# A change to a kernel

A Trainium2 kernel in Tile. Each change is traced through the code before it is run; then its result is given, and at the end why.

## The inputs

The reference program's inputs, by name, type and shape:

~~~text
x: float32 [3125, 128]
src: int32 [100000]
dst: int32 [100000]
edge_type_8: int32 [100000]
L0_gnn_W1: float32 [128, 128]
L0_gnn_b1: float32 [128]
L0_gnn_g1: float32 [128]
L0_gnn_beta1: float32 [128]
L0_gnn_W2: float32 [128, 128]
L0_gnn_b2: float32 [128]
L0_gnn_g2: float32 [128]
L0_gnn_beta2: float32 [128]
L0_gnn_W3: float32 [128, 128]
L0_gnn_b3: float32 [128]
L0_gnn_g3: float32 [128]
L0_gnn_beta3: float32 [128]
L1_gnn_W: float32 [128, 128]
L1_gnn_b: float32 [128]
L2_gnn_eps: float32 [1]
L2_gnn_W1: float32 [128, 128]
L2_gnn_b1: float32 [128]
L2_gnn_g1: float32 [128]
L2_gnn_beta1: float32 [128]
L2_gnn_W2: float32 [128, 128]
L2_gnn_b2: float32 [128]
L2_gnn_g2: float32 [128]
L2_gnn_beta2: float32 [128]
L3_gnn_W1: float32 [8, 128, 256]
L3_gnn_root1: float32 [128, 256]
L3_gnn_b1: float32 [256]
L3_gnn_W2: float32 [8, 256, 128]
L3_gnn_root2: float32 [256, 128]
L3_gnn_b2: float32 [128]
~~~

## The kernel

This version passes the check below. Parts that the changes do not touch are left out, as marked.

~~~python
from contextlib import ExitStack
import concourse.bass as bass
import concourse.tile as tile
from concourse import mybir
from concourse.masks import make_identity
from concourse._compat import with_exitstack
F32 = mybir.dt.float32
BF = mybir.dt.bfloat16
I32 = mybir.dt.int32
F32R = mybir.dt.float32r
U8 = mybir.dt.uint8
U16 = mybir.dt.uint16
# ... lines 13 to 16 left out
DRAM = bass.MemoryType.DRAM
WAIT = mybir.DependencyInfo(mybir.DependencyClass.Sync, mybir.DependencyReason.DATA)
P = 128
D = 128
N = 3125
NB = 25
NP = NB * P
R = 8
RM = 6
# ... lines 26 to 35 left out
SPAN = ((0, 13), (13, 25))
HMAX = 13
def cols(m0, nb):
    return slice(m0 * P, (m0 + nb) * P)
def bcast(ap, n):
    return bass.AP(tensor=ap.tensor, offset=ap.offset, ap=[[0, P], [1, n]])
CH = ((0, 4), (4, 3), (7, 4), (11, 3), (14, 4), (18, 3), (21, 4))
SB = 13
NC2 = 2 * SB
SL = 64
HL = 49 * 64
ND = 14
NG = NB - ND
GT = [34] * (NG - 1) + [15]
GM = 34
GW = 24
PU = 16
def first(t):
    return min(max(4 * t - 8, 0), P - GW)
@with_exitstack
def listed(ctx: ExitStack, tc: tile.TileContext, p: dict, out: bass.AP, bad):
    nc = tc.nc
    const = ctx.enter_context(tc.tile_pool(name="f_const", bufs=1))
    small = ctx.enter_context(tc.tile_pool(name="f_small", bufs=2))
    dram = ctx.enter_context(tc.tile_pool(name="f_dram", bufs=1, space=DRAM))
    ident = const.tile([P, P], F32, name="ident")
    make_identity(nc, ident)
    identb = const.tile([P, P], BF, name="identb")
    nc.vector.tensor_copy(identb, ident)
    onesb = const.tile([P, 1], BF, name="onesb")
    nc.vector.memset(onesb, 1.0)
    ones = const.tile([P, P], F32, name="ones")
    nc.vector.memset(ones, 1.0)
    eps_ln = const.tile([P, 1], F32, name="eps_ln")
    nc.vector.memset(eps_ln, EPS)
    def column(name, n=1):
        t = const.tile([P, n], F32, name=f"c_{name}")
        with nc.allow_non_contiguous_dma(reason="a bias"):
            nc.scalar.dma_start(t, p[name].rearrange("(n p) -> p n", p=P))
        return t
    pk = dram.tile([E + GM * P, 1], I32, name="pk")
# ... lines 77 to 83 stand in the diff
    ht_d = dram.tile([R * NP, 3 * D], BF, name="ht_d")
    xa = const.tile([P, NB, D], F32, name="xa")
    iota2 = const.tile([P, R * NB, 2], BF, name="iota2")
    nc.gpsimd.iota(iota2, pattern=[[1, R * NB], [0, 2]], base=1, channel_multiplier=0,
                   allow_small_or_imprecise_dtypes=True)
    gkey = const.tile([P, NG, GM], BF, name="gkey")
    gsrc = [const.tile([P, NG, GM], I32, name=f"gsrc{i}") for i in range(2)]
    def normalise(y, v, nb, shared=False):
        st = small.tile([P, 4, 6], F32, name="st")
        mv = small.tile([P, 4, 2], F32, name="mv")
        for i in range(nb):
            nc.vector.bn_stats(st[:, i, :], v[:, i, :])
            nc.vector.bn_aggr(mv[:, i, :], st[:, i, :])
        rs = small.tile([P, 4], F32, name="rs")
        nc.scalar.activation(rs[:, :nb], mv[:, :nb, 1], AF.Sqrt, bias=eps_ln, scale=1.0)
        nc.vector.reciprocal(rs[:, :nb], rs[:, :nb])
        if shared:
            ng = small.tile([P, 4], F32, name="ng")
            nc.vector.scalar_tensor_tensor(ng[:, :nb], mv[:, :nb, 0], -1.0, rs[:, :nb],
                                           op0=OP.mult, op1=OP.mult)
        for i in range(nb):
            if shared and i % 2 == 0:
                nc.scalar.activation(y[:, i, :], v[:, i, :], AF.Identity, bias=ng[:, i : i + 1],
                                     scale=rs[:, i : i + 1])
                continue
            nc.vector.tensor_scalar(
                y[:, i, :], v[:, i, :], mv[:, i, 0:1], rs[:, i : i + 1],
                op0=OP.subtract, op1=OP.mult,
            )
    def over_rows(row, n):
# ... lines 114 to 116 left out
    with tc.tile_pool(name="f_bg", bufs=1) as bg, tc.tile_pool(
        name="f_ps", bufs=1, space=PSUM
    ) as psum:
        up = bg.tile([P, 1], F32, name="up")
        nc.vector.memset(up[:SL], 1.0)
        nc.vector.memset(up[SL:], 256.0)
        kT = bg.tile([P, SB, 3, P], BF, name="kT")
        kq = bg.tile([P, SB, P], BF, name="kq")
        begin = bg.tile([P, SB, 2], F32, name="begin")
        def one_hot(o, key, b, u, width, of=None):
            j0 = (b % 2) * 64 + u * PU
            k = kT[:, b // 2, key, j0 : j0 + PU].rearrange("p (j i) -> p j i", i=2)
# ... lines 129 to 132 left out
        with tc.tile_pool(name="f_t1", bufs=1) as t1:
            ei = [t1.tile([EP, ET], I32, name=f"e_{n}") for n in ("dst", "src", "edge_type_8")]
            for t, name in zip(ei, ("dst", "src", "edge_type_8")):
# ... lines 136 to 140 left out
            nc.gpsimd.iota(nid, pattern=[[2 * P, SB], [1, 2]], base=0, channel_multiplier=2,
# ... lines 142 to 158 left out
            nc.scalar.copy(smb, t[:, :500])
# ... lines 160 to 169 left out
            def search(s):
# ... lines 171 to 174 left out
                own = slice(2 * s, 2 * s + 2)
# ... lines 176 to 189 left out
            def keys(s):
                own = slice(2 * s, 2 * s + 2)
# ... lines 192 to 207 left out
                for k, src in ((kb[:, 0, :], f[0]), (kb[:, 1, :], f[1]), (kq[:, s, :], qf)):
                    nc.vector.scalar_tensor_tensor(
                        k.rearrange("p (h t) -> p h t", h=2), src, 1.0, v, op0=OP.add, op1=OP.mult
                    )
                t = psum.tile([P, 1024], BF, name="mi", tag="mi", bufs=2)
                for i, k in enumerate((kb[:, 0, :], kb[:, 1, :], kq[:, s, :])):
                    nc.tensor.transpose(t[:, cols(i, 1)], k, identb)
                nc.scalar.copy(kT[:, s], t[:, : 3 * P].rearrange("p (k c) -> p k c", k=3))
            row = [psum.tile([P, 512], F32, name="acc", tag="acc", bufs=2) for _ in range(2)]
            indp = t1.tile([P, NB, 4], F32, name="indp")
            def total(b):
                at = t1.tile([P, NB, P], BF, name="at", bufs=2)
                for u in range(64 // PU):
# ... lines 221 to 228 left out
                    nc.scalar.copy(
# ... lines 230 to 235 left out
                for i, (m0, nb) in enumerate(((0, 7), (7, 6), (13, 6), (19, 6))):
# ... lines 237 to 250 left out
            for s in range(SB):
                if s + 2 < SB:
                    search(s + 2)
                if s + 1 < SB:
# ... lines 255 to 259 left out
            for g in range(2):
# ... lines 261 to 263 left out
                for i in range(4 * g, min(7, 4 * g + 4)):
                    q, w = 32 * (i % 4), min(512, NP - 512 * i)
                    nc.scalar.copy(rs[q : q + 1, :w], row[g][q : q + 1, :w])
                for c in range(4):
                    nc.tensor.transpose(t[:, cols(c, 1)], rs[:, cols(c, 1)], ident)
# ... lines 269 to 278 left out
            at0 = t1.tile([P, 2, SB], F32, name="at0")
            for i in range(2):
                nc.vector.tensor_scalar(at0[:, i], fine.rearrange("p (s h) -> p s h", h=2)[:, :, 0],
                                        ident[:, 64 * i : 64 * i + 1], None, op0=OP.mult)
            t = psum.tile([P, 512], F32, name="mi", tag="mi", bufs=2)
            nc.tensor.matmul(t[:, :NC2], ones, at0.rearrange("p i s -> p (i s)"), start=True, stop=True)
            nc.scalar.copy(begin, t[:, :NC2].rearrange("p (i s) -> p s i", i=2))
# ... lines 286 to 290 left out
        def relations():
            cnt = bg.tile([P, NC2, R + 1], F32, name="cnt")
            nc.vector.memset(cnt[:, :, R], 0.0)
            for r in range(R):
                ge = bg.tile([P, SB * P], BF, name="ge")
# ... lines 296 to 298 left out
            inv = bg.tile([P, SB, 2, R], F32, name="inv")
            c4 = cnt.rearrange("p (s h) r -> p s h r", h=2)
            nc.vector.tensor_sub(inv, c4[:, :, :, :R], c4[:, :, :, 1:])
            nc.vector.tensor_scalar(inv, inv, 1.0, None, op0=OP.max)
            nc.vector.reciprocal(inv, inv)
            it = bg.tile([R * SB, P, 2], F32, name="it")
            for h in range(2):
                t = psum.tile([P, 512], F32, name="mi", tag="mi", bufs=2)
                iv = bg.tile([P, R, SB], F32, name="iv", bufs=1)
                nc.vector.tensor_copy(iv, inv[:, :, h].rearrange("p s r -> p r s"))
                nc.tensor.transpose(t[: R * SB, :P], iv.rearrange("p r s -> p (r s)"), ident)
                nc.scalar.copy(it[:, :, h], t[: R * SB, :P])
            nc.gpsimd.dma_start(inv_d[:], it.rearrange("p c h -> p (c h)"))
            nc.gpsimd.dma_start(inv_n.rearrange("(s p h) r -> p s (h r)", p=P, h=2),
                                inv.rearrange("p s h r -> p s (h r)"))
            yield
            lines = bg.tile([P, 1], F32, name="lines")
            nc.gpsimd.iota(lines, pattern=[[0, 1]], base=0, channel_multiplier=P,
                           allow_small_or_imprecise_dtypes=True)
            gi = bg.tile([P, SB, 2], I32, name="gi")
            nc.vector.tensor_scalar(gi, begin, lines, None, op0=OP.add)
            ge, gd = [bg.tile([GM, NG, P], I32, name=n, tag="rb", bufs=2) for n in ("gedge", "gdst")]
            for g in range(NG):
                b = ND + g
# ... lines 323 to 333 left out
            gd = bg.tile([P, NG, GM], F32, name="gd")
            gt = bg.tile([P, NG, GM], I32, name="gt")
            for o, a in ((gd, gf[0]), (gt, gf[1])):
                t = psum.tile([P, 512], F32, name="mi", tag="mi", bufs=2)
                for g in range(NG):
                    nc.tensor.transpose(t[:, g * GM : (g + 1) * GM], a[:, g, :], ident[:GM, :GM])
                nc.scalar.copy(o, t[:, : NG * GM].rearrange("p (g t) -> p g t", t=GM))
                yield
            gy = bg.tile([P, NG, GM], I32, name="gy")
# ... lines 343 to 346 left out
            gw = bg.tile([P, NG, GM], F32, name="gw")
            gb = bg.tile([P, NG, GM], F32, name="gb")
            nc.gpsimd.iota(gw, pattern=[[0, NG], [4, GM]], base=-8, channel_multiplier=0,
                           allow_small_or_imprecise_dtypes=True)
            nc.gpsimd.iota(gb, pattern=[[P, NG], [0, GM]], base=ND * P, channel_multiplier=0,
                           allow_small_or_imprecise_dtypes=True)
            nc.vector.tensor_scalar(gw, gw, 0.0, float(P - GW), op0=OP.max, op1=OP.min)
            nc.vector.tensor_add(gw, gw, gb)
            nc.vector.tensor_sub(gd, gd, gw)
            nc.vector.tensor_scalar(gw, gd, 0.0, None, op0=OP.is_ge)
            nc.vector.scalar_tensor_tensor(gw, gd, float(GW), gw, op0=OP.is_lt, op1=OP.mult)
            nc.vector.scalar_tensor_tensor(gd, gd, float(R), gy, op0=OP.mult, op1=OP.add)
            nc.vector.scalar_tensor_tensor(gkey, gd, 1.0, gw, op0=OP.add, op1=OP.mult)
            nc.vector.memset(gw[:, NG - 1, GT[-1] :], 0.0)
            gs = bg.tile([P, 1], F32, name="gs")
            nc.vector.tensor_reduce(gs, gw, axis=AX.XY, op=OP.add)
            t = psum.tile([P, 512], F32, name="mi", tag="mi", bufs=2)
            nc.tensor.matmul(t[:, :1], ones, gs, start=True, stop=True)
            nc.vector.tensor_add(gs, t[:, :1], begin[:, ND // 2, ND % 2 : ND % 2 + 1])
            bad2 = bg.tile([P, 1], I32, name="bad2")
            nc.vector.tensor_scalar(bad2, gs, float(E), None, op0=OP.not_equal)
            nc.vector.tensor_tensor(bad, bad, bad2, op=OP.max)
            yield
            def hots(b, u):
                lo = bg.tile([P, PU // 2, P, 2], BF, name="rlo", bufs=2)
                one_hot(lo, 0, b, u, P)
                flat = lo.rearrange("p a c i -> p (a c i)")
                nc.vector.tensor_scalar(flat, flat, up, None, op0=OP.mult)
                hq = bg.tile([P, PU // 2, R * NB, 2], BF, name="rhq", bufs=2)
                one_hot(hq, 2, b, u, R * NB)
                return lo, hq
            units = [(b, u) for b in range(ND) for u in range(64 // PU)]
            nxt = hots(*units[0])
            rb = None
            n = 0
            for i, (b, u) in enumerate(units):
                lo, hq = nxt
# ... lines 384 to 390 stand in the diff
                        j = v * 4 + k
# ... lines 392 to 398 stand in the diff
                        nc.scalar.copy(o, src)
                    else:
                        nc.vector.tensor_copy(o, src)
                    if v == 1:
                        yield
# ... lines 404 to 411 stand in the diff
        with tc.tile_pool(name="f_nd", bufs=1) as nd:
            nc.vector.memset(xa[:, NB - 1, :], 0.0)
            nc.scalar.dma_start(
                xa[:, : NB - 1, :], p["x"][: (NB - 1) * P].rearrange("(b p) d -> p b d", p=P)
            )
            nc.scalar.dma_start(xa[: N - (NB - 1) * P, NB - 1, :], p["x"][(NB - 1) * P :])
            def square(name):
                t = nd.tile([D, D], F32, name=f"w_{name}")
                nc.scalar.dma_start(t, p[name])
                return t
            def row(name):
                t = nd.tile([P, D], F32, name=f"r_{name}")
                nc.scalar.dma_start(t, bcast(p[name], D))
                return t
            w0 = [square(f"L0_gnn_W{i}") for i in (1, 2, 3)]
            r0 = [[row(f"L0_gnn_{n}{i}") for n in ("b", "g", "beta")] for i in (1, 2, 3)]
            wl = square("L1_gnn_W")
            bl = row("L1_gnn_b")
            def split(pieces, m0, nb, v):
                a, b, c = [t[:, m0 : m0 + nb, :] for t in pieces]
                nc.scalar.copy(a, v)
                e = nd.tile([P, 4, D], F32, name="e", bufs=2)[:, :nb, :]
                nc.vector.tensor_sub(e, v, a)
                nc.scalar.copy(b, e)
                nc.vector.tensor_sub(c, e, b)
            def parts():
                t = nd.tile([P, 3, NB, D], BF, name="parts", bufs=2)
                return [t[:, i] for i in range(3)]
            def load_a(k0, m0, nb):
                m = nd.tile([P, 5 * 512], BF, name="m", bufs=6)
# ... lines 442 to 453 left out
            def fill(rate):
                ahead[0] += rate
                while ahead[0] >= 1.0:
                    next(work, None)
                    ahead[0] -= 1.0
            def product(pieces, load, done, rate, more=None):
                for m0, nb in CH:
                    acc = psum.tile([P, 512], F32, name="acc", tag="acc", bufs=2)
                    o = acc[:, : nb * P]
                    for k0 in range(0, NB, 5):
                        m = load(k0, m0, nb)
                        for k in range(k0, k0 + 5):
                            for i, x in enumerate(pieces):
# ... lines 467 to 469 left out
                        fill(rate)
# ... lines 471 to 473 left out
            def evicted(acc, nb):
                pt = nd.tile([P, 512], F32, name="pt", bufs=2)
                nc.scalar.copy(pt[:, : nb * P], acc[:, : nb * P])
# ... lines 477 to 483 left out
            for m0, nb in CH:
# ... lines 485 to 488 left out
            for layer in range(3):
                nxt = parts()
                def done(m0, nb, acc, layer=layer, nxt=nxt):
# ... lines 492 to 503 left out
                    xs = xa[:, m0 : m0 + nb, :]
# ... lines 505 to 510 left out
                    else:
                        nc.vector.scalar_tensor_tensor(vs, vs, 0.0, xs, op0=OP.max, op1=OP.add)
                        normalise(xs, v, nb)
                        split(nxt, m0, nb, xs)
# ... lines 515 to 518 left out
            nc.tensor.transpose(t[:, :P], wl, ident)
            nc.scalar.copy(wt, t[:, :P])
            nxt = parts()
            def done1(m0, nb, acc, nxt=nxt):
# ... lines 523 to 529 left out
                xs = xa[:, m0 : m0 + nb, :]
                nc.vector.tensor_add(v[:, :nb, :], v[:, :nb, :], xs)
                normalise(xs, v, nb)
                split(nxt, m0, nb, xs)
# ... lines 534 to 537 left out
            nc.scalar.dma_start(eps_c, bcast(p["L2_gnn_eps"], 1))
            nc.vector.tensor_scalar(eps_i, ident, eps_c, None, op0=OP.mult)
# ... lines 540 to 542 left out
            def linear(y, i, src, m0, nb):
                o = psum.tile([P, 512], F32, name="mi", tag="mi", bufs=2)
                nc.tensor.matmul(o[:, : nb * P], w2[i], src, start=True, stop=True)
# ... lines 546 to 552 left out
            def batchnorm_relu(y, i):
                _, g, beta = c2[i]
                ends = [(a, min(a + 512, N)) for a in range(0, N, 512)]
                st = small.tile([P, len(ends), 6], F32, name="bst")
                for j, (a, b) in enumerate(ends):
                    nc.vector.bn_stats(st[:, j, :], y[:, a:b])
                mv = small.tile([P, 2], F32, name="bmv")
                nc.vector.bn_aggr(mv, st)
                s = small.tile([P, 2], F32, name="bsc")
                nc.scalar.activation(s[:, 0:1], mv[:, 1:2], AF.Sqrt, bias=eps_ln, scale=1.0)
                nc.vector.reciprocal(s[:, 0:1], s[:, 0:1])
                nc.vector.tensor_mul(s[:, 0:1], s[:, 0:1], g)
                nc.vector.tensor_mul(s[:, 1:2], mv[:, 0:1], s[:, 0:1])
                nc.vector.tensor_sub(s[:, 1:2], beta, s[:, 1:2])
                for m0, nb in CH:
                    c = cols(m0, nb)
                    nc.scalar.activation(y[:, c], y[:, c], AF.Relu, bias=s[:, 1:2], scale=s[:, 0:1])
            product(cur, load_t, done2, 1.3, own)
            for _ in work:
                pass
            batchnorm_relu(y1, 0)
            y2 = nd.tile([P, NP], F32, name="y2", tag="parts", bufs=2)
            for m0, nb in CH:
                linear(y2, 1, y1[:, cols(m0, nb)], m0, nb)
            batchnorm_relu(y2, 1)
            for m0, nb in CH:
                t = psum.tile([P, 512], F32, name="bld", tag="bld", bufs=2)
                for i in range(nb):
                    o = t[:, cols(i, 1)]
                    nc.tensor.matmul(o, y2[:, cols(m0 + i, 1)], ident, start=True, stop=False)
                    nc.tensor.matmul(o, ident, xa[:, m0 + i, :], start=False, stop=True)
# ... lines 584 to 590 stand in the diff
        root2 = rp.tile([P, 2, D], F32, name="root2")
# ... lines 592 to 602 stand in the diff
        def split2(pieces, m0, nb, x):
            hi, lo = [t[:, m0 : m0 + nb, :] for t in pieces]
            nc.scalar.copy(hi, x)
            nc.vector.tensor_sub(lo, x, hi.bitcast(F32))
        def store3(rows, x):
            n = x.shape[1]
            t = rp.tile([P, 4, 3, D], BF, name="t3", bufs=2)
            a, b, c = [t[:, :n, i, :] for i in range(3)]
            e = rp.tile([P, 4, D], F32, name="e3", bufs=2)[:, :n, :]
            nc.scalar.copy(a, x)
            nc.vector.tensor_sub(e, x, a)
            nc.scalar.copy(b, e)
# ... lines 615 to 632 stand in the diff
                    nc.vector.tensor_copy(v, src)
# ... lines 634 to 648 stand in the diff
                wn = min(P, HL - b * P)
                iv = rp.tile([P, P * R], F32, name="invn", bufs=1)
                nc.scalar.dma_start(iv[:, : wn * R],
                                    bcast(inv_n.rearrange("n r -> (n r)")[b * P * R :], wn * R))
                acc = psum.tile([P, P * R], F32, name="ga", tag="ga", bufs=2)
                seen = set()
                for t in range(GT[g]):
                    if t % 4 == 0:
                        nt = min(4, GM - t)
                        oh = rp.tile([P, 2, GW * R, 2], BF, name="oh", bufs=3)
                        nc.vector.tensor_tensor(
                            oh[:, : nt // 2],
                            iota2[:, None, : GW * R, :].to_broadcast([P, nt // 2, GW * R, 2]),
                            gkey[:, g, t : t + nt].rearrange("p (j i) -> p j i", i=2)[:, :, None, :]
                            .to_broadcast([P, nt // 2, GW * R, 2]),
                            op=OP.is_equal,
                        )
                    gx = rp.tile([P, 3, D], BF, name="gx", bufs=12)
                    nc.gpsimd.indirect_dma_start(
                        out=gx.rearrange("p i c -> p (i c)"), out_offset=None, in_=table[:],
                        in_offset=bass.IndirectOffsetOnAxis(ap=rows[:, g, t : t + 1], axis=0),
                    )
                    c0 = first(t) * R
                    ends = [c0] + ([512] if c0 < 512 < c0 + GW * R else []) + [c0 + GW * R]
                    for i in range(3):
                        for a, z in zip(ends, ends[1:]):
                            nc.tensor.matmul(
                                acc[:, a:z], gx[:, i, :], oh[:, t % 4 // 2, a - c0 : z - c0, t % 2],
                                start=(a // 512 not in seen), stop=(t == GT[g] - 1 and i == 2),
                                skip_group_check=True,
                            )
                            seen.add(a // 512)
                    yield
                put(b, wn, acc[:, : wn * R], iv[:, : wn * R])
                yield
        with tc.tile_pool(name="f_z", bufs=1) as zp:
            w1 = zp.tile([P, R, O1], F32, name="w1")
            nc.scalar.dma_start(w1, p["L3_gnn_W1"].rearrange("r i o -> i r o"))
            wr = zp.tile([P, 2, R, D], F32, name="wr")
            for a in range(2):
                nc.scalar.dma_start(wr[:, a], p["L3_gnn_W2"][:, a * P : (a + 1) * P, :].rearrange("r i o -> i r o"))
            root1 = zp.tile([P, O1], F32, name="root1")
            nc.scalar.dma_start(root1, p["L3_gnn_root1"])
            xs = pair()
            hT = rp.tile([P, 2, NP], F32, name="hT", tag="big", bufs=2)
            nc.vector.memset(hT[:, :, HL:], 0.0)
            for m0, nb in CH:
                split2(xs, m0, nb, x3[:, m0 : m0 + nb, :])
# ... lines 697 to 709 stand in the diff
                    for r in range(R):
# ... lines 711 to 719 stand in the diff
                            nc.tensor.matmul(o, hT[:, a, cols(b, 1)],
                                             wr[:, a, r : r + 4, :].rearrange("p r c -> p (r c)"),
                                             start=(a == 0), stop=(a == 1))
                        store3(ht_d.rearrange("(r n) c -> n r c", r=R)[b * P : (b + 1) * P, r : r + 4],
                               blocks(o))
            zg = [None]
            def put1(b, wn, acc, inv):
                m0, nb = [c for c in CH if c[0] <= b < c[0] + c[1]][0]
                if b == m0:
                    zg[0] = zp.tile([P, R, 512], F32, name="z", bufs=2)
                o = zg[0][:, :, (b - m0) * P : (b - m0) * P + wn].rearrange("p r n -> p n r")
# ... lines 731 to 746 stand in the diff
            def fetch(r):
                pieces = pair()
                for m0 in range(0, NB, 5):
                    t = hp.tile([P, 5, 3, D], BF, name="back", bufs=2)
                    r0 = r * NP + m0 * P
                    nc.sync.dma_start(t.rearrange("p b i c -> p b (i c)"),
                                      ht_d[r0 : r0 + 5 * P].rearrange("(b p) c -> p b c", p=P))
                    f = hp.tile([P, 5, D], F32, name="f", bufs=2)
                    nc.vector.tensor_add(f, t[:, :, 0], t[:, :, 1])
                    nc.vector.tensor_add(f, f, t[:, :, 2])
                    split2(pieces, m0, 5, f)
                return pieces
            oT = hp.tile([P, NP], F32, name="oT")
            for m0, nb in CH:
                o = psum.tile([P, 512], F32, name="mi", tag="mi", bufs=2)
                for a in range(2):
                    nc.tensor.matmul(o[:, : nb * P], root2[:, a, :], hT[:, a, cols(m0, nb)],
                                     start=(a == 0), stop=(a == 1))
                nc.scalar.activation(oT[:, cols(m0, nb)], o[:, : nb * P], AF.Identity, bias=b2)
            def finish(m0, nb):
                t = psum.tile([P, 512], F32, name="mi", tag="mi", bufs=2)
                for i in range(nb):
                    nc.tensor.transpose(t[:, cols(i, 1)], oT[:, cols(m0 + i, 1)], ident)
                y = hp.tile([P, 4, D], F32, name="y", bufs=2)
                nc.vector.tensor_add(y[:, :nb, :], blocks(t[:, : nb * P]), x3[:, m0 : m0 + nb, :])
                normalise(y, y, nb)
                full = min(m0 + nb, NB - 1)
                nc.scalar.dma_start(out[m0 * P : full * P].rearrange("(b p) d -> p b d", p=P), y[:, : full - m0, :])
                if full < m0 + nb:
                    nc.scalar.dma_start(out[full * P :], y[: N - full * P, full - m0, :])
            def put2(b, wn, acc, inv):
                s = hp.tile([P, P * R], F32, name="sg", bufs=1)
                nc.vector.tensor_mul(s[:, : wn * R], acc, inv)
                e = hp.tile([P, P], F32, name="eg", bufs=1)
                nc.vector.tensor_reduce(e[:, :wn], s[:, : wn * R].rearrange("p (n r) -> p n r", r=R),
                                        axis=AX.X, op=OP.add)
                c = slice(b * P, b * P + wn)
                nc.vector.tensor_add(oT[:, c], oT[:, c], e[:, :wn])
                for m0, nb in CH:
                    if b == m0 + nb - 1:
                        finish(m0, nb)
            work = gathered(ht_d, gsrc[1], put2)
            ahead[0] = -14
# ... lines 790 to 803 stand in the diff
                        finish(m0, nb)
                hr = nxt
            for _ in work:
                pass
@with_exitstack
def general(ctx: ExitStack, tc: tile.TileContext, p: dict, out: bass.AP):
    nc = tc.nc
    const = ctx.enter_context(tc.tile_pool(name="const", bufs=1))
    small = ctx.enter_context(tc.tile_pool(name="small", bufs=3))
    dram = ctx.enter_context(tc.tile_pool(name="dram", bufs=1, space=DRAM))
    ident = const.tile([P, P], F32, name="ident")
    make_identity(nc, ident)
    eps_ln = const.tile([P, 1], F32, name="eps_ln")
    nc.vector.memset(eps_ln, EPS)
    def column(name, n=1):
        t = const.tile([P, n], F32, name=f"c_{name}")
        with nc.allow_non_contiguous_dma(reason="a bias"):
            nc.scalar.dma_start(t, p[name].rearrange("(n p) -> p n", p=P))
        return t
    TAIL = 8 * EP
    few = dram.tile([NQ * NP * NP + TAIL, 1], F32, name="few")
    rel = dram.tile([RM * NP * NP + TAIL, 1], F32, name="rel")
    adj = dram.tile([NP, NP], F32, name="adj")
    adj_t = dram.tile([NP, NP], F32, name="adj_t")
    inv_d = dram.tile([R * NB, P], F32, name="inv_d")
    few_v = few[: NQ * NP * NP].rearrange("(b p c) o -> b p (c o)", p=P, c=NP)
    rel_v = rel[: RM * NP * NP].rearrange("(b p c) o -> b p (c o)", p=P, c=NP)
    adj_v = adj.rearrange("(b p) c -> p b c", p=P)
    adjt_v = adj_t.rearrange("(b p) c -> p b c", p=P)
    xa = const.tile([P, NB, D], F32, name="xa")
# ... lines 834 to 854 left out
    def aggregate(lhs, load, psum, done, each=None, step=None):
        for h in range(2):
            accs = [psum.tile([P, 512], F32, name="acc", tag="acc", bufs=5) for _ in HALVES[h]]
            c0 = SPAN[h][0]
            for k in range(NB):
                m = load(k, h)
                for acc, (m0, nb) in zip(accs, HALVES[h]):
                    own = each is not None and m0 <= k < m0 + nb
                    mms = [(acc[:, : nb * P], m[:, cols(m0 - c0, nb)], k == 0, k == NB - 1)]
# ... lines 864 to 871 left out
    def loader(pool, view, last):
        def load(k, h):
            b0, b1 = SPAN[h]
            m = pool.tile([P, HMAX * P], F32, name="m", tag="m", bufs=6)
            ld = nc.sync.dma_start(m[:, : (b1 - b0) * P], view(k)[:, b0 * P : b1 * P])
# ... lines 877 to 880 left out
    def transposed(psum, src, m0, nb):
        t = psum.tile([P, 512], F32, name="mi", tag="mi", bufs=2)
        for i in range(nb):
            nc.tensor.transpose(t[:, cols(i, 1)], src(m0 + i), ident)
        return t
    with tc.tile_pool(name="edges", bufs=1) as ed, tc.tile_pool(
        name="rows", bufs=2
    ) as wk, tc.tile_pool(name="ps", bufs=1, space=PSUM) as psum:
# ... lines 889 to 896 left out
        for t, base in ((few, NQ * NP * NP), (rel, RM * NP * NP)):
# ... lines 898 to 907 left out
        with tc.tile_pool(name="pre", bufs=1) as pre:
# ... lines 909 to 911 left out
            for t, name in ((si, "src"), (di, "dst"), (ei, "edge_type_8")):
# ... lines 913 to 915 left out
            nc.scalar.dma_start(diag, ident[:, None, :].to_broadcast([P, NB, P]))
            lows, highs = [], []
            for n, (lo, hi, t) in enumerate(((s_lo, s_hi, si), (d_lo, d_hi, di))):
# ... lines 919 to 939 left out
        before = ed.tile([EP, (2 * FG - 1) * EP], F32, name="before")
        nc.gpsimd.iota(before, pattern=[[1, (2 * FG - 1) * EP]], base=-(FG - 1) * EP,
                       channel_multiplier=-1, allow_small_or_imprecise_dtypes=True)
        nc.vector.tensor_scalar(before, before, 0.0, DUP - 1.0, op0=OP.is_lt, op1=OP.mult)
        nc.vector.tensor_scalar(before, before, 1.0, None, op0=OP.add)
# ... lines 945 to 947 left out
        def count(table, base, idx, key, skip, g_n, sb, lo, hi, n_hi, hist, last):
            keyf = key.bitcast(F32)
            w = g_n * EP
            keys = dram.tile([ET, EP], F32, name=f"keys{base}")
            for c in range(ET // 100):
                pt = psum.tile([P, 512], F32, name="mi", tag="mi", bufs=2)
                nc.tensor.transpose(pt[:100, :EP], keyf[:, c * 100 : (c + 1) * 100], ident[:EP, :EP])
# ... lines 955 to 959 left out
            for s in range(ET // sb):
                own = slice(s * sb, (s + 1) * sb)
                rows = wk.tile([P, 20 * EP], F32, name="rows", tag="rows", bufs=2)
                nc.sync.dma_start(rows[:, : sb * EP], bcast(keys[s * sb :], sb * EP))
# ... lines 964 to 1009 left out
        for s, _ in enumerate(fews):
            cl = clear(rel[s * piece : (s + 1) * piece])
            tc.add_manual_dep(cl.ins, last_a[0].ins.name, WAIT, reason="spread over the groups")
        with tc.tile_pool(name="nodes", bufs=1) as nd:
# ... lines 1014 to 1027 left out
            def row(name):
                t = nd.tile([P, D], F32, name=f"r_{name}")
                nc.scalar.dma_start(t, bcast(p[name], D))
# ... lines 1031 to 1034 left out
            rels = count(rel, RM * NP * NP, idx_r, key_r, far, 5, 20, d_lo, d_hi, R * NB, cnt, last_r)
            ahead = [0.0]
            def fill(k, h, m, rate=0.5):
                ahead[0] += rate
# ... lines 1039 to 1044 left out
            def fold(lhs, done):
                for h in range(2):
                    for m0, nb in HALVES[h]:
                        acc = psum.tile([P, 512], F32, name="acc", tag="acc", bufs=5)
                        for k in range(m0, m0 + nb):
                            for dh in range(2):
                                b0, b1 = SPAN[dh]
                                w = (b1 - b0) * P
# ... lines 1053 to 1058 left out
                                nc.scalar.dma_start(adjt_v[:, k, b0 * P : b1 * P], m[:, :w])
                                at = nd.tile([P, HMAX, P], F32, name="at", tag="at", bufs=2)
                                for c0, cn in HALVES[dh]:
                                    t = transposed(psum, lambda b: m[:, cols(b - b0, 1)], c0, cn)
                                    nc.scalar.copy(at[:, c0 - b0 : c0 - b0 + cn, :],
                                                   t[:, : cn * P].rearrange("p (b c) -> p b c", c=P))
                                nc.scalar.dma_start(adj_v[:, b0:b1, cols(k, 1)], at[:, : b1 - b0, :])
                                for b in range(b0, b1):
                                    nc.tensor.matmul(acc[:, cols(k - m0, 1)], lhs(b), at[:, b - b0, :],
# ... lines 1068 to 1071 left out
            for layer in range(3):
                v = nd.tile([P, NB, D], F32, name="v", tag="v", bufs=1)
                un = nd.tile([P, NB, D], F32, name="un", tag="u", bufs=2) if layer < 2 else None
                def done(h, m0, nb, acc, layer=layer, v=v, un=un):
                    pt = nd.tile([P, 512], F32, name="pt", tag="pt", bufs=3)
                    nc.scalar.copy(pt[:, : nb * P], acc[:, : nb * P])
# ... lines 1078 to 1089 left out
                    b0, b1 = SPAN[h]
                    n = b1 - b0
                    normalise(v, v, b0, b1)
                    vs = v[:, b0:b1, :]
                    nc.vector.tensor_mul(vs, vs, over_rows(g, n))
                    nc.vector.tensor_add(vs, vs, over_rows(beta, n))
                    if un is not None:
                        nc.vector.scalar_tensor_tensor(
                            un[:, b0:b1, :], vs, 0.0, dinv[:, b0:b1, None].to_broadcast([P, n, D]),
                            op0=OP.max, op1=OP.mult,
                        )
                    else:
                        nc.vector.scalar_tensor_tensor(vs, vs, 0.0, x0[:, b0:b1, :],
                                                       op0=OP.max, op1=OP.add)
                        normalise(x1, v, b0, b1)
# ... lines 1105 to 1113 left out
            nc.scalar.copy(wt, t[:, :P])
            hl1 = nd.tile([P, NB, D], F32, name="hl1", tag="u", bufs=2)
            for m0, nb in HALVES[0] + HALVES[1]:
                t = transposed(psum, lambda b: x1[:, b, :], m0, nb)
                xt = nd.tile([P, 512], F32, name="xt", tag="pt", bufs=3)
                nc.scalar.copy(xt[:, : nb * P], t[:, : nb * P])
# ... lines 1120 to 1129 left out
            def done1(h, m0, nb, acc):
                pt = nd.tile([P, 512], F32, name="pt", tag="pt", bufs=3)
                nc.scalar.copy(pt[:, : nb * P], acc[:, : nb * P])
# ... lines 1133 to 1142 left out
            nc.scalar.dma_start(eps_c, bcast(p["L2_gnn_eps"], 1))
            nc.vector.tensor_scalar(eps_i, ident, eps_c, None, op0=OP.mult)
# ... lines 1145 to 1147 left out
            def linear(y, i, src, m0, nb):
                o = psum.tile([P, 512], F32, name="mi", tag="mi", bufs=2)
                nc.tensor.matmul(o[:, : nb * P], w2[i], src, start=True, stop=True)
                nc.scalar.activation(y[:, cols(m0, nb)], o[:, : nb * P], AF.Identity, bias=c2[i][0])
            def done2(h, m0, nb, acc):
                pt = nd.tile([P, 512], F32, name="pt", tag="pt", bufs=3)
                nc.scalar.copy(pt[:, : nb * P], acc[:, : nb * P])
                linear(y1, 0, pt[:, : nb * P], m0, nb)
            def batchnorm_relu(y, i):
# ... lines 1157 to 1159 left out
                for j, (a, b) in enumerate(parts):
# ... lines 1161 to 1169 left out
                for m0, nb in HALVES[0] + HALVES[1]:
                    c = cols(m0, nb)
                    nc.scalar.activation(y[:, c], y[:, c], AF.Relu, bias=s[:, 1:2], scale=s[:, 0:1])
# ... lines 1173 to 1177 left out
            for c in range(2):
                t = psum.tile([P, 512], F32, name="mi", tag="mi", bufs=2)
                nc.tensor.transpose(t[:100, :P], inv_c[:, c * 100 : (c + 1) * 100], ident)
                it = wk.tile([100, P], F32, name="it", tag="it")
                nc.scalar.copy(it, t[:100, :P])
                nc.sync.dma_start(inv_d[c * 100 : (c + 1) * 100], it)
# ... lines 1184 to 1197 left out
    x3 = xa
    with tc.tile_pool(name="rel", bufs=1) as rp, tc.tile_pool(
        name="psr", bufs=1, space=PSUM
    ) as psum:
        w1 = rp.tile([P, R, O1], F32, name="w1")
        nc.scalar.dma_start(w1, p["L3_gnn_W1"].rearrange("r i o -> i r o"))
        root1 = rp.tile([P, O1], F32, name="root1")
        nc.scalar.dma_start(root1, p["L3_gnn_root1"])
        b1 = column("L3_gnn_b1", 2)
        wr = rp.tile([P, 2, R, D], F32, name="wr")
        for a in range(2):
            nc.scalar.dma_start(wr[:, a], p["L3_gnn_W2"][:, a * P : (a + 1) * P, :].rearrange("r i o -> i r o"))
        root2 = rp.tile([P, 2, D], F32, name="root2")
        nc.scalar.dma_start(root2, p["L3_gnn_root2"].rearrange("(a i) o -> i a o", i=P))
        b2 = column("L3_gnn_b2")
        def load_inv(r, h):
            b0, b1_ = SPAN[h]
            t = rp.tile([P, HMAX * P], F32, name="inv", tag="inv", bufs=2)
            nc.scalar.dma_start(t[:, : (b1_ - b0) * P], bcast(inv_d[r * NB + b0 :], (b1_ - b0) * P))
            return t
        hT = rp.tile([P, 2, NP], F32, name="hT")
        x3t = rp.tile([P, NP], F32, name="x3t")
        for m0, nb in HALVES[0] + HALVES[1]:
            t = psum.tile([P, 512], F32, name="mi", tag="mi", bufs=2)
            for i in range(nb):
                nc.tensor.transpose(t[:, cols(i, 1)], x3[:, m0 + i, :], ident)
            nc.scalar.copy(x3t[:, cols(m0, nb)], t[:, : nb * P])
        loads = [loader(rp, lambda k, r=r: rel_v[r * NB + k], last_r) for r in range(RM)]
        loads += [loader(rp, lambda k, q=q: few_v[q * NB + k], last_a) for q in range(1, NQ)]
        def products(h, r, lhs, inv, put):
            b0 = SPAN[h][0]
            accs = [psum.tile([P, 512], F32, name="acc", tag="acc", bufs=6) for _ in HALVES[h]]
            for k in range(NB):
                m = loads[r](k, h)
                for acc, (m0, nb) in zip(accs, HALVES[h]):
                    nc.tensor.matmul(acc[:, : nb * P], lhs(k), m[:, cols(m0 - b0, nb)],
                                     start=(k == 0), stop=(k == NB - 1))
            for acc, (m0, nb) in zip(accs, HALVES[h]):
                put(m0, nb, acc, inv[:, cols(m0 - b0, nb)])
        with tc.tile_pool(name="z", bufs=1) as zp:
            for h in range(2):
                b0 = SPAN[h][0]
                z = zp.tile([P, R, HMAX * P], F32, name="z")
                for r in range(R):
                    def put(m0, nb, acc, inv, r=r):
                        nc.vector.tensor_mul(z[:, r, cols(m0 - b0, nb)], acc[:, : nb * P], inv)
                    products(h, r, lambda k: x3[:, k, :], load_inv(r, h), put)
                for m0, nb in HALVES[h]:
                    for a in range(2):
                        o = psum.tile([P, 512], F32, name="mi", tag="mi", bufs=2)
                        c = slice(a * P, (a + 1) * P)
                        nc.tensor.matmul(o[:, : nb * P], root1[:, c], x3t[:, cols(m0, nb)],
                                         start=True, stop=False)
                        for r in range(R):
                            nc.tensor.matmul(o[:, : nb * P], w1[:, r, c], z[:, r, cols(m0 - b0, nb)],
                                             start=False, stop=(r == R - 1))
                        nc.scalar.activation(hT[:, a, cols(m0, nb)], o[:, : nb * P], AF.Relu,
                                             bias=b1[:, a : a + 1])
        with tc.tile_pool(name="hr", bufs=1) as hp:
            def project(r):
                hr = hp.tile([P, NB, D], F32, name="hr", bufs=2)
                for m0, nb in HALVES[0] + HALVES[1]:
                    o = psum.tile([P, 512], F32, name="mi", tag="mi", bufs=2)
                    for i in range(nb):
                        for a in range(2):
                            nc.tensor.matmul(o[:, cols(i, 1)], hT[:, a, cols(m0 + i, 1)], wr[:, a, r, :],
                                             start=(a == 0), stop=(a == 1))
                    nc.scalar.copy(hr[:, m0 : m0 + nb, :],
                                   o[:, : nb * P].rearrange("p (b c) -> p b c", c=D))
                return hr
            oT = hp.tile([P, NP], F32, name="oT")
            for m0, nb in HALVES[0] + HALVES[1]:
                o = psum.tile([P, 512], F32, name="mi", tag="mi", bufs=2)
                for a in range(2):
                    nc.tensor.matmul(o[:, : nb * P], root2[:, a, :], hT[:, a, cols(m0, nb)],
                                     start=(a == 0), stop=(a == 1))
                nc.scalar.activation(oT[:, cols(m0, nb)], o[:, : nb * P], AF.Identity, bias=b2)
            def gather(m0, nb, acc, inv):
                s = hp.tile([P, 512], F32, name="s", bufs=3)
                nc.vector.tensor_mul(s[:, : nb * P], acc[:, : nb * P], inv)
                c = cols(m0, nb)
                nc.vector.tensor_add(oT[:, c], oT[:, c], s[:, : nb * P])
            hr = project(0)
            for r in range(R):
                nxt = None
                for h in range(2):
                    products(h, r, lambda k, hr=hr: hr[:, k, :], load_inv(r, h), gather)
                    if h == 0 and r + 1 < R:
                        nxt = project(r + 1)
                hr = nxt
            y = hp.tile([P, NB, D], F32, name="y")
            for h in range(2):
                for m0, nb in HALVES[h]:
                    t = psum.tile([P, 512], F32, name="mi", tag="mi", bufs=2)
                    for i in range(nb):
                        nc.tensor.transpose(t[:, cols(i, 1)], oT[:, cols(m0 + i, 1)], ident)
                    nc.vector.tensor_add(
                        y[:, m0 : m0 + nb, :], t[:, : nb * P].rearrange("p (b c) -> p b c", c=D),
                        x3[:, m0 : m0 + nb, :],
                    )
                b0, b1_ = SPAN[h]
                normalise(y, y, b0, b1_)
                full = min(b1_, NB - 1)
                nc.sync.dma_start(out[b0 * P : full * P].rearrange("(b p) d -> p b d", p=P), y[:, b0:full, :])
# ... lines 1302 to 1309 left out
_INS = (
    ["x", "src", "dst", "edge_type_8"]
# ... lines 1312 to 1335 left out
~~~

## The check

Each version is built for the chip and then run in the instruction-level simulator with its race detector on. The run must end, and the outputs must be finite and agree with the reference within bounds. A version can fail by a data race, a semaphore race, a deadlock, NaN or inf, wrong values, a read of memory that it has not written, or a refusal by the build. The simulator fills memory that was never written with NaN and refuses most reads of bytes that still belong to an earlier tile. Tile gives a tile its slot at its first write; tiles of one tag take their slots in the order in which the code first writes them, while other ready work may be reordered; a deadlock over slots is found when the kernel is built. The race detector takes semaphore waits and drains, with what follows from them, as order. Queue order serves between TensorE's matmuls and transposes, except in the row-tile case below; on another engine it does not order a compute instruction's write after an earlier compute instruction's read, whatever the distance. It also counts as data races, when nothing orders them, two engines on one PSUM bank and 32-partition quadrant, reads included; two matmuls from different row tiles of one tiling mode into one bank and quadrant; and two Pool instructions in which different Q7 cores both read or both write the same 16 partitions, the cores being counted from each operand's start partition. A wait on an engine's compute instruction covers its earlier compute instructions. Most reads of SBUF or PSUM bytes last written under another tensor's name are refused, padding included.

## Change 1, to the kernel above

~~~diff
--- before.py
+++ after.py
@@ -77,7 +77,7 @@
     dsf = dram.tile([E // 200, 200], F32, name="dsf")
     adj = dram.tile([NB, P, NP], BF, name="adj")
     adj_t = dram.tile([NB, P, NB, P], BF, name="adj_t")
-    rel = [dram.tile([ND, P, NB, P], U8, name=f"rel{r}") for r in range(R)]
+    rel = [dram.tile([2 * ND, P, NB, 64], U8, name=f"rel{r}") for r in range(R)]
     inv_d = dram.tile([R * SB, 2 * P], F32, name="inv_d")
     inv_n = dram.tile([SB * 2 * P, R], F32, name="inv_n")
     xt_d = dram.tile([NP, 3 * D], BF, name="xt_d")
@@ -384,7 +384,7 @@
                 if i + 1 < len(units):
                     nxt = hots(*units[i + 1])
                 if u == 0:
-                    rb = bg.tile([P, R * NB, 64], U16, name="rb", bufs=2)
+                    rb = bg.tile([P, 2, R * NB, 32], U16, name="rb", bufs=2)
                 for v in range(PU // 4):
                     pt = psum.tile([P, 4, 256], F32, name="bld", tag="bld", bufs=2)
                     for k in range(4):
@@ -392,7 +392,7 @@
                         nc.tensor.matmul(pt[:, k, : R * NB], lo[:, j // 2, :, j % 2], hq[:, j // 2, :, j % 2],
                                          start=True, stop=True)
                     j0 = u * PU + v * 4
-                    o = rb[:, :, j0 : j0 + 4]
+                    o = rb[:, j0 // 32, :, j0 % 32 : j0 % 32 + 4]
                     src = pt[:, :, : R * NB].rearrange("p j q -> p q j")
                     n += 1
                     if n % 5 < 4:
@@ -404,8 +404,8 @@
                 if u == 64 // PU - 1:
                     for r in range(R):
                         nc.gpsimd.dma_start(
-                            rel[r][b].rearrange("p s d -> p (s d)").bitcast(U16),
-                            rb[:, r * NB : (r + 1) * NB, :].rearrange("p s j -> p (s j)"),
+                            rel[r][2 * b : 2 * b + 2].rearrange("h p s d -> p h (s d)").bitcast(U16),
+                            rb[:, :, r * NB : (r + 1) * NB, :].rearrange("p h s j -> p h (s j)"),
                         )
                 yield
         work = relations()
@@ -584,7 +584,8 @@
                 normalise(xa[:, m0 : m0 + nb, :], blocks(t), nb, True)
     O1 = 256
     x3 = xa
-    DENSE = [c for c in CH if c[0] < ND]
+    CW = 7 * 64
+    DENSE = [(7 * i, (7 * i + 1) // 2, (7 * i + 7) // 2 - (7 * i + 1) // 2) for i in range(2 * ND // 7)]
     with tc.tile_pool(name="f_rel", bufs=1) as rp, tc.tile_pool(
         name="f_psr", bufs=1, space=PSUM
     ) as psum:
@@ -592,11 +593,11 @@
         nc.scalar.dma_start(root2, p["L3_gnn_root2"].rearrange("(a i) o -> i a o", i=P))
         b1 = column("L3_gnn_b1", 2)
         b2 = column("L3_gnn_b2")
-        def load_inv(r, m0, nb):
-            t = rp.tile([P, 512], F32, name="inv", bufs=2)
-            v = inv_d.rearrange("r c -> (r c)")[r * SB * 2 * P + m0 * P :]
-            nc.scalar.dma_start(t[:, : nb * P], bcast(v, nb * P))
-            return t[:, : nb * P]
+        def load_inv(r, h0):
+            t = rp.tile([P, CW], F32, name="inv", bufs=2)
+            v = inv_d.rearrange("r c -> (r c)")[r * SB * 2 * P + h0 * 64 :]
+            nc.scalar.dma_start(t, bcast(v, CW))
+            return t
         def pair():
             t = rp.tile([P, 2, NB, D], F32R, name="hilo", tag="big", bufs=2)
             return [t[:, 0], t[:, 1]]
@@ -615,18 +616,15 @@
             nc.vector.tensor_sub(c, e, b)
             nc.sync.dma_start(rows, t[:, :n].rearrange("p b i c -> p b (i c)"))
         ahead = [0.0]
-        def relation(r, m0, nb, pieces, work, rate):
+        def relation(r, h0, pieces, work, rate):
             acc = psum.tile([P, 512], F32, name="acc", tag="acc", bufs=2)
-            w = nb * P
+            m8 = rp.tile([P, 7, NB, 64], U8, name="m8", bufs=2)
+            nc.sync.dma_start(m8.rearrange("p h k d -> p h (k d)"),
+                              rel[r][h0 : h0 + 7].rearrange("h p k d -> p h (k d)"))
             for g in range(5):
-                m8 = rp.tile([P, 4, 5, P], U8, name="m8", bufs=6)
-                nc.sync.dma_start(
-                    m8[:, :nb].rearrange("p b k d -> p b (k d)"),
-                    rel[r][m0 : m0 + nb, :, 5 * g : 5 * g + 5].rearrange("b p k d -> p b (k d)"),
-                )
-                m = rp.tile([P, 5, 4 * P + 8], F32R, name="m", bufs=3)
-                v = m[:, :, :w].rearrange("p k (b d) -> p k b d", d=P)
-                src = m8[:, :nb].rearrange("p b k d -> p k b d")
+                m = rp.tile([P, 5, CW + 8], F32R, name="m", bufs=3)
+                v = m[:, :, :CW].rearrange("p k (h d) -> p k h d", d=64)
+                src = m8[:, :, 5 * g : 5 * g + 5].rearrange("p h k d -> p k h d")
                 if g % 2:
                     nc.scalar.copy(v, src)
                 else:
@@ -634,15 +632,14 @@
                 for k in range(5):
                     for i, x in enumerate(pieces):
                         nc.tensor.matmul(
-                            acc[:, :w], x[:, 5 * g + k, :],
-                            m[:, k, :w],
+                            acc[:, :CW], x[:, 5 * g + k, :], m[:, k, :CW],
                             start=(g == 0 and k == 0 and i == 0), stop=(g == 4 and k == 4 and i == 1),
                         )
                 ahead[0] += rate
                 while ahead[0] >= 1.0:
                     next(work, None)
                     ahead[0] -= 1.0
-            return acc[:, :w]
+            return acc[:, :CW]
         def gathered(table, rows, put):
             for g in range(NG):
                 b = ND + g
@@ -697,13 +694,13 @@
             for m0, nb in CH:
                 store3(xt_d[m0 * P : (m0 + nb) * P].rearrange("(b p) c -> p b c", p=P),
                        x3[:, m0 : m0 + nb, :])
-            def linear1(z, m0, nb):
-                w = min(nb * P, HL - m0 * P)
+            def linear1(z, c0, w, whole):
+                b0 = c0 // P
                 x3t = zp.tile([P, 512], F32, name="x3t", bufs=1)
                 t = psum.tile([P, 512], F32, name="mi", tag="mi", bufs=2)
-                for i in range(nb):
-                    nc.tensor.transpose(t[:, cols(i, 1)], x3[:, m0 + i, :], ident)
-                nc.scalar.copy(x3t[:, : nb * P], t[:, : nb * P])
+                for b in range(b0, -(-(c0 + w) // P)):
+                    nc.tensor.transpose(t[:, cols(b - b0, 1)], x3[:, b, :], ident)
+                nc.scalar.copy(x3t[:, :w], t[:, c0 - b0 * P : c0 - b0 * P + w])
                 for a in range(2):
                     o = psum.tile([P, 512], F32, name="mi", tag="mi", bufs=2)
                     c = slice(a * P, (a + 1) * P)
@@ -711,9 +708,9 @@
                         nc.tensor.matmul(o[:, :w], w1[:, r, c], z[:, r, :w],
                                          start=(r == 0), stop=False)
                     nc.tensor.matmul(o[:, :w], root1[:, c], x3t[:, :w], start=False, stop=True)
-                    nc.scalar.activation(hT[:, a, m0 * P : m0 * P + w], o[:, :w], AF.Relu,
+                    nc.scalar.activation(hT[:, a, c0 : c0 + w], o[:, :w], AF.Relu,
                                          bias=b1[:, a : a + 1])
-                for b in range(m0, m0 + nb):
+                for b in whole:
                     for r in range(0, R, 4):
                         o = psum.tile([P, 512], F32, name="mi", tag="mi", bufs=2)
                         for a in range(2):
@@ -731,16 +728,16 @@
                 nc.vector.tensor_mul(o, acc.rearrange("p (n r) -> p n r", r=R),
                                      inv.rearrange("p (n r) -> p n r", r=R))
                 if b == m0 + nb - 1:
-                    linear1(zg[0], m0, nb)
+                    linear1(zg[0], m0 * P, min(nb * P, HL - m0 * P), range(m0, m0 + nb))
             work = gathered(xt_d, gsrc[0], put1)
             ahead[0] = -14
-            for m0, nb in DENSE:
+            for h0, m0, nb in DENSE:
                 z = zp.tile([P, R, 512], F32, name="z", bufs=2)
                 for r in range(R):
-                    inv = load_inv(r, m0, nb)
-                    acc = relation(r, m0, nb, xs, work, 2.2)
-                    nc.vector.tensor_mul(z[:, r, : nb * P], acc, inv)
-                linear1(z, m0, nb)
+                    inv = load_inv(r, h0)
+                    acc = relation(r, h0, xs, work, 2.2)
+                    nc.vector.tensor_mul(z[:, r, :CW], acc, inv)
+                linear1(z, h0 * 64, CW, range(m0, m0 + nb))
             for _ in work:
                 pass
         with tc.tile_pool(name="f_hr", bufs=1) as hp:
@@ -790,14 +787,13 @@
             hr = fetch(0)
             for r in range(R):
                 nxt = None
-                for i, (m0, nb) in enumerate(DENSE):
-                    inv = load_inv(r, m0, nb)
-                    acc = relation(r, m0, nb, hr, work, 2.2)
-                    s = hp.tile([P, 512], F32, name="s", bufs=2)
-                    w = nb * P
-                    nc.vector.tensor_mul(s[:, :w], acc, inv)
-                    c = cols(m0, nb)
-                    nc.vector.tensor_add(oT[:, c], oT[:, c], s[:, :w])
+                for i, (h0, m0, nb) in enumerate(DENSE):
+                    inv = load_inv(r, h0)
+                    acc = relation(r, h0, hr, work, 2.2)
+                    s = hp.tile([P, CW], F32, name="s", bufs=2)
+                    nc.vector.tensor_mul(s, acc, inv)
+                    c = slice(h0 * 64, h0 * 64 + CW)
+                    nc.vector.tensor_add(oT[:, c], oT[:, c], s)
                     if i == 0 and r + 1 < R:
                         nxt = fetch(r + 1)
                     if r == R - 1:
~~~

### Trace

**Step 1. The hunks.**
- `rel`: eight DRAM tiles, from `[14, P, 25, 128]` to `[28, P, 25, 64]` U8, so the first index is now a half block.
- `rb`: `[P, 200, 64]` becomes `[P, 2, 200, 32]` U16. The evacuation slice `o` and the eight Pool stores follow.
- `DENSE`: the chunks of CH below ND become four triples `(h0, m0, nb)`; `CW` = 448.
- `load_inv`: tile `inv` is CW wide, at offset `h0 * 64`.
- `relation`: one `m8` `[P, 7, 25, 64]` with bufs=2 replaces five `[P, 4, 5, P]` with bufs=6; `m` narrows to CW + 8 columns.
- `linear1`: takes `c0`, `w` and a range `whole`. It touches `x3t`, `mi`, `hT` and `ht_d`.
- `put1` and both dense loops: new arguments; `s` is CW wide.

**Step 2. Packing into `rb`.** Does the pair order survive? `j0 = u * PU + v * 4` runs 0, 4, ..., 60. At u=0, v=0 the slice is `rb[:, 0, :, 0:4]`; at u=1, v=3 (j0=28) it is half 0, 28:32; at u=2, v=0 (j0=32) it is half 1, 0:4; at u=3, v=3 (j0=60) it is half 1, 28:32. No slice crosses a half. One U16 holds columns 2j and 2j+1, so 32 of them are 64 bytes, the new last dim. A partition holds 2·200·32·2 = 25600 bytes, the same as before.

**Step 3. The store.** The destination `rel[r][2 * b : 2 * b + 2]` becomes p, 2, 1600 bytes, or 800 U16 after the bitcast. The source is p, 2, 25·32 = 800. Shapes agree, dim 0 is the partition on the SBUF side, and b=13 writes halves 26 and 27, the last. All 28 are filled by b = 0..13.

**Step 4. The load in `relation`.** `rel[r][h0 : h0 + 7]` with h0 = 0, 7, 14, 21 ends at 28, in bounds. Both sides are p, 7, 1600. `v` is p, 5, 7, 64, equal to `src`. The matmuls read only `:CW`, which `v` writes in full: 448 fp32 columns, 1792 bytes, inside one 2 KiB bank. Rotation over two `m8` slots is tracked by tile.

**Step 5. `load_inv`.** Row r of `inv_d.rearrange("r c -> (r c)")` starts at r·3328, as 2·SB·P = 3328. The last chunk reads columns 1344 to 1791. The map written by `it.rearrange("p c h -> p (c h)")` is in node order, so a 64-column offset is as good as a 128-column one.

**Step 6. Space.** `m8` goes from 6·2560 = 15360 to 2·11200 = 22400 bytes; `m` from 3·10400 to 3·9120; `inv` loses 512. The net is +2688 bytes. The printed tiles of `f_rel` sum to 133728 bytes: big 51200, t3 6144, e3 4096, invn 4096, oh 4608, gx 9216, m8 22400, m 27360, inv 3584, root2 1024. `f_z` adds 8192 + 8192 + 1024 + 32768 + 2048 = 52224. The constants and `f_small` add about 21 KB, giving roughly 207000 bytes against about 208 KiB usable, as the Trainium skill's page on SBUF gives. Some constants are in lines left out, but the visible sum fits.

**Step 7. `linear1` transposes.** For c0=448, w=448: b0=3 and the end is ceil(896/128) = 7, four blocks into 512 columns; the copy takes 64:512. For c0=0 the end is 4 and columns 0:448 are copied. For c0=896: blocks 7 to 10. For c0=1344: b0=10, end 14, slice 64:512. Each copied column was written. `hT[:, a, c0 : c0 + w]` thus covers 0..1791 over four calls. Correct.

**Step 8. Which blocks does `whole` name?** The triples by hand:
- i=0: (0, 1//2 = 0, 7//2 - 0 = 3), so blocks 0, 1, 2.
- i=1: (7, 8//2 = 4, 14//2 - 4 = 3), so blocks 4, 5, 6.
- i=2: (14, 15//2 = 7, 21//2 - 7 = 3), so blocks 7, 8, 9.
- i=3: (21, 22//2 = 11, 28//2 - 11 = 3), so blocks 11, 12, 13.

Block 3 (columns 384 to 511) is cut at 448, and block 10 (1280 to 1407) at 1344. The start rounds up and the end rounds down, so neither chunk claims them. Does another writer store them? `store3(ht_d..., blocks(o))` stands only under `for b in whole`. The other caller, `put1`, passes `range(m0, m0 + nb)` with b ≥ 14: chunks (14,4), (18,3), (21,4). Blocks 3 and 10 of `ht_d` have no store, for all eight relations.

**Step 9. Who reads those rows?** `fetch(r)` walks `for m0 in range(0, NB, 5)` and loads `ht_d[r0 : r0 + 5 * P]`. With r=0, m0=0 it reads rows 0 to 639, and rows 384 to 511 were never written. With m0=10 the rows of block 10 follow. `ht_d` is a fresh DRAM tile, so the bytes are the fill, which is NaN. `hr = fetch(0)` stands before the relation loop, so this read happens on every schedule. If the run went on past this load, `split2` would then spread NaN into both pieces, and every dense matmul would take it in.

**Step 10. Remaining places.** `finish(m0, nb)` at r = R - 1 uses the same triples, so `out` rows of blocks 3 and 10 are never stored either. `oT` is updated by slices of 448 that tile 0..1791 exactly, and whole blocks of each finished chunk are complete by then. `put1` keeps its earlier arithmetic: at m0=21, w = min(512, 3136 - 2688) = 448 and four blocks are transposed.

**Step 11. Weighing.** No build refusal or race appears in the printed changes. The certain fault is the two skipped blocks. The first to be met is the load in `fetch(0)` of never-written `ht_d` rows; NaN on the way and missing output rows are its later faces. The forecast is a failure by a read of unwritten memory, with a report of NaN as the nearest alternative label.

Verdict before the run: it reads memory that it has not written, or goes out of bounds (chance of passing: 2 in 100).

### Result

The version produced NaN or inf.

~~~text
NonfiniteError: ht_d_95 has 49152 nan elements, 20%
~~~

## Trying a fix

Steps 8 and 9 found this fault. In `NonfiniteError: ht_d_95 has 49152 nan elements, 20%`, 49152 is 128 rows of 384 elements, one block in the five that a load of `fetch` reads. `DENSE` must give each straddling block, 3 and 10, to the chunk that completes it, for `linear1` and `finish` alike.

~~~diff
--- before.py
+++ after.py
@@ -586,5 +586,5 @@
     x3 = xa
     CW = 7 * 64
-    DENSE = [(7 * i, (7 * i + 1) // 2, (7 * i + 7) // 2 - (7 * i + 1) // 2) for i in range(2 * ND // 7)]
+    DENSE = [(7 * i, 7 * i // 2, (7 * i + 7) // 2 - 7 * i // 2) for i in range(2 * ND // 7)]
     with tc.tile_pool(name="f_rel", bufs=1) as rp, tc.tile_pool(
         name="f_psr", bufs=1, space=PSUM
~~~

The triples become (0, 0, 3), (7, 3, 4), (14, 7, 3) and (21, 10, 4), so blocks 0 to 13 are each named once. Block 3 is stored after chunk 1 has filled the rest of its `hT` columns, and block 10 after chunk 3; `oT` is complete in the same way. At most four blocks fit `finish`, and no tile grows. The remaining risk is a fault in the second dense loop that the NaN hid. Chance of passing: 91 in 100.

The patched version passed the check.

The pass confirms that the new starts close the gap in `ht_d`, and the second dense loop also ran clean, so the NaN hid no further fault that the check sees; the patched version was not run on a chip. The patch cures the fault and gives up nothing of the change. The same line also restores the `finish` calls for blocks 3 and 10; no run tested that effect alone.

## Why change 1 failed

The deciding rule comes from the check's description: memory that was never written holds NaN. Before the change every entry of `DENSE` was a chunk of CH, cut at whole blocks, so no block straddled two calls of `linear1`. With 448-column chunks, a block cut in two has to be projected by the call that completes its `hT` columns, or by a later one. A chip would be harmed too (not run): by the code it would use stale DRAM contents, and `finish(m0, nb)` would leave the output rows of both blocks unstored.

The trace in hindsight. The forecast of a failure and its cause were right, but the class put first, in step 11 and in the verdict, was a read of unwritten memory; the result was NaN or inf, which step 11 had only as the nearest alternative. Step 8 decided it by running the four triples, and step 9 followed the gap to `fetch`.

Step 9 is false in "every dense matmul would take it in". Had the run gone on past the load, only blocks 3 and 10 of `pieces` would hold NaN, so 2 blocks times 2 pieces, 4 of the 50 matmuls of one `relation` call, would read it; the accumulator would still be spoiled.

Step 10's second fault, output rows of blocks 3 and 10 never stored, is mended by the same line in the patched version. Step 6's total leaned on constants in lines left out; the patched version keeps the same tiles and passes, which settles that space doubt, and likewise the doubts over packing, `load_inv` offsets and `linear1` slices.

To carry over. When a change cuts chunks at half-block edges but later work goes by whole blocks, list each chunk's blocks and check that every straddling block is taken up, by the chunk that completes it or by a later one.
